# A change to a kernel

A Trainium2 kernel in raw Bass. Each change is traced through the code before it is run; then its result is given, and at the end why.

## The inputs

From the reference program:

~~~python
kernel_name = 'mk_recurrent_d1_jaxref_r8_442af5'
~~~

The reference program's inputs, by name, type and shape:

~~~text
L0_attn_x: float32 [2, 1024, 512]
L0_attn_Wq: float32 [512, 512]
L0_attn_Wkv: float32 [512, 256]
L0_attn_Wo: float32 [512, 512]
L0_attn_bo: float32 [512]
L0_ffn_gate_w: float32 [1376, 512]
L0_ffn_up_w: float32 [1376, 512]
L0_ffn_down_w: float32 [512, 1376]
L0_ffn_gate_a: float32 [16, 512]
L0_ffn_gate_b: float32 [1376, 16]
L0_ffn_up_a: float32 [16, 512]
L0_ffn_up_b: float32 [1376, 16]
L0_ffn_down_a: float32 [16, 1376]
L0_ffn_down_b: float32 [512, 16]
~~~

## The kernel

This version passes the check below. Parts that the changes do not touch are left out, as marked.

~~~python
from contextlib import ExitStack
from itertools import accumulate
import concourse.bass as bass
from concourse import mybir
F32 = mybir.dt.float32
F32R = mybir.dt.float32r
BF16 = mybir.dt.bfloat16
ACT = mybir.ActivationFunctionType
ALU = mybir.AluOpType
AX = mybir.AxisListType
P = 128
C = 512
LOWEST = -3.0e38
DMA = 16
B, T, D, F, R = 2, 1024, 512, 1376, 16
H, G = 32, 8
HD, REP = D // H, H // G
TOK = B * T
KT = D // P
NCH, TT = TOK // C, C // P
NT = TOK // P
NH = -(-F // P)
rows = [min(P, F - P * h) for h in range(NH)]
FULL = F // P
# ... lines 25 to 29 left out
HALF_ROWS = P // 2
BESIDE_ROWS, LR = 32, 96
BT_COLS = [512, 512, F - 1024]
# ... lines 33 to 37 left out
NJ = len(JOBS)
# ... lines 39 to 51 left out
S_BANKS, ST_BANKS = 3, 2
STREAM = []
# ... lines 54 to 61 left out
POSITION = {entry: p for p, entry in enumerate(STREAM)}
# ... lines 63 to 71 left out
KEYS_BLOCK = NBLK - 1
LEADING = [(c, blk) for c in range(2) for blk in (KEYS_BLOCK, 0)]
BESIDE = {2: (0, 1), 3: (1, 1)}
AFTER = [(0, 2), (1, 2), (0, 3), (1, 3)] + [(c, blk) for blk in range(NBLK - 1) for c in (2, 3)]
# ... lines 76 to 86 stand in the diff
    return t - 1 if 1 <= t <= NT // 2 else None
def bank_order():
    for c in range(2):
        for k in range(KT):
            yield "turn", c, k
    for c, blk in LEADING:
        yield "proj", c, blk
    for c in range(2):
        yield "value", c, 0
    for c in BESIDE:
        for k in range(KT):
            yield "turn", c, k
        yield ("proj", *BESIDE[c])
        yield "proj", c, KEYS_BLOCK
        yield "value", c, 0
    for c, blk in AFTER[:SOON]:
        yield "proj", c, blk
    for i in range(2):
        yield "fold", 0, i
    for h in range(NH):
        for c in range(NCH):
            yield "hidden", h, c
            if c == 1:
                if h + 1 < NH:
                    for i in range(2):
                        yield "fold", h + 1, i
# ... lines 113 to 118 stand in the diff
            yield "out", t - 1, 0
# ... lines 120 to 128 stand in the diff
TAIL = TOTAL - LEAD - EARLY - MIDDLE
# ... lines 130 to 136 stand in the diff
        else:
            used, turn = (turn,), 1 - turn
        places[kind, a, b] = used
        prior[kind, a, b] = sorted({last[n] for n in used} - {None})
        for n in used:
            last[n] = u
# ... lines 143 to 160 left out
    for _ in background:
# ... lines 162 to 169 left out
    for kind, n in STREAM:
# ... lines 171 to 180 left out
def matmul_hi_lo(pe, out, lhs_hi, lhs_lo, rhs_hi, rhs_lo, start, stop):
    pe.matmul(out, lhs_hi, rhs_hi, start=start, stop=False)
    pe.matmul(out, lhs_hi, rhs_lo, start=False, stop=False)
    return pe.matmul(out, lhs_lo, rhs_hi, start=False, stop=stop)
def layer(nc, x, Wq, Wkv, Wo, bo, gate_w, up_w, down_w, low_a, low_b, low_a_down, low_b_down, out):
# ... lines 186 to 190 left out
    with ExitStack() as ctx:
        def sbuf(stack, name, shape, dt=F32):
            return stack.enter_context(nc.sbuf_tensor(name, shape, dt))
# ... lines 194 to 197 left out
        def sem(name):
            return ctx.enter_context(nc.semaphore(name))
# ... lines 200 to 214 left out
        ring = sbuf(ctx, "ring", [P, 8, D])
# ... lines 216 to 243 left out
        a_raw = raw_low[:, 0:2 * D].rearrange("p (i n) -> p i n", i=2)
        b_raw = raw_low[:, 2 * D:2 * D + 2 * F].rearrange("p (i n) -> p i n", i=2)
        x_in = ring[:, :, :].rearrange("p (a t) d -> p a t d", a=2)
        with ExitStack() as second:
            dh = sbuf(second, "down_hi", [P, NH, D], F32R)
            dl = sbuf(second, "down_lo", [P, NH, D], F32R)
            woh = sbuf(second, "wo_hi", [P, KT, D], F32R)
# ... lines 251 to 262 stand in the diff
        st = [psum(f"st{i}") for i in range(ST_BANKS)]
        ob = psum("o")
        bank = [psum(f"bank{i}") for i in range(2)]
        id_made = sem("id_made")
# ... lines 267 to 280 left out
        x0_landed = [sem(f"x0_landed{t}") for t in range(TT)]
# ... lines 282 to 306 left out
        hid_stored = [sem(f"hid_stored{i}") for i in range(2)]
        d_hi = sem("d_hi")
        d_lo = sem("d_lo")
        wo_landed = sem("wo_landed")
# ... lines 311 to 320 stand in the diff
        r1_done = sem("r1_done")
        r2_done = sem("r2_done")
        r3_done = sem("r3_done")
        out_stored = [sem(f"out_stored{i}") for i in range(8)]
        loaded = [[sem(f"loaded{i}_{pair}") for pair in range(2)] for i in range(2)]
# ... lines 326 to 335 left out
        exp_done = sem("exp_done")
        masked = sem("masked")
# ... lines 338 to 343 left out
        x_rows = x.rearrange("b t d -> (b t) d").rearrange("(c t p) d -> c p t d", p=P, t=TT)
        x_tiles = x.rearrange("b t d -> (b t) d").rearrange("(n p) d -> n p d", p=P)
# ... lines 346 to 350 left out
        def bank_of(key):
            return (*bank, *sb_, *st, ob)[BANKS[key][0]]
        def wait_filled(engine, key):
            engine.wait_ge(filled, NUMBER[key] + 1)
# ... lines 355 to 360 stand in the diff
                        fold=(w_lo, 2 * a + b + 1), down_fold=(d_lo, a + 1), down=(y_done, a + 1),
                        out=(r1_done, a + 1))[kind],
        def low_down_piece(n):
            src = low_b_down if n == 3 else low_a_down[:, 512 * n:512 * n + BT_COLS[n]]
            return ring[0:LR, (RAW_LOW + n) % 8, 0:src.shape[-1]], src
# ... lines 366 to 371 left out
        def head_rows(h, n):
            return slice(64 * (h % 2), 64 * (h % 2) + n)
        block = ctx.enter_context(nc.Block())
        @block.gpsimd
        def _(pool):
# ... lines 377 to 403 left out
            def finish(h, c):
                hp, n = rows[h], NCH * h + c
                pool.wait_ge(gate_read, n + 1)
                pool.wait_ge(up_read, n + 1)
                pool.tensor_tensor(th[0:hp, n % 2], th[0:hp, n % 2], hid[0:hp, n % 2], ALU.mult).then_inc(tanh_used, 1)
                pool.wait_ge(tanh_used, n + 1)
                pool.tensor_tensor(hid[0:hp, n % 2], th[0:hp, n % 2], hid[0:hp, n % 2], ALU.add).then_inc(hid_done, 1)
            def low_hidden(h, c):
                hp, n = rows[h], NCH * h + c
# ... lines 413 to 416 left out
            def low_context(t):
                pool.wait_ge(ch_done, t + 1)
                pool.tensor_tensor(cl[:, t % 3], cr[:, t % 3], ch[:, t % 3], ALU.subtract).then_inc(cl_done, 1)
# ... lines 420 to 426 left out
            def background():
# ... lines 428 to 441 left out
                for h in range(NH):
                    for c in range(NCH):
                        at = NUMBER_STEPS["hidden", h, c] - STEPS["hidden"] + KT
                        yield at - done
                        done = at
                        if h or c:
                            low_hidden(*divmod(NCH * h + c - 1, NCH))
                        yield STEPS["hidden"] - KT
                        done += STEPS["hidden"] - KT
# ... lines 451 to 461 stand in the diff
                        low_context(context_beside(t))
                    yield STEPS["down"] - LOWER_AT
                    if 1 <= t <= NT // 2:
                        yield STEPS["out"]
                        add(t - 1)
                for t in range(NT // 2, NT):
                    yield STEPS["out"]
                    if t + 2 < NT:
                        low_context(t + 2)
                    add(t)
            interleave(attention(), background())
        @block.sync
        def _(sp):
            def load_x(c):
                if c >= 2:
                    wait_filled(sp, ("turn", c - 2, KT - 1))
                sp.dma_start(x_in[:, c % 2], x_rows[c]).then_inc(x_landed[c % 2], DMA)
            def load_first():
# ... lines 480 to 482 left out
                for h in range(2):
                    sp.dma_start(k[head_rows(h, ROWS), 0, 0:C].bitcast(F32), k_dram[0][:, 0:C]).then_inc(first_loaded[0], DMA)
# ... lines 485 to 487 left out
            def store_projection(c, blk):
# ... lines 489 to 491 left out
                hi, lo = (tile.bitcast(F32) for tile in projected(n))
# ... lines 493 to 499 left out
                for j, part_ in enumerate(parts):
                    sp.dma_start(dst[:, j], part_).then_inc(p_stored[n % 2], DMA)
# ... lines 502 to 506 left out
            def load_raw(n):
                if n in (0, 4):
                    wait_filled(sp, ("turn", 2 + n // 4, KT - 1))
                before = n - 8
                if before >= RAW_DOWN:
                    wait_filled(sp, ("down_fold", before - RAW_DOWN, 0))
                elif before >= RAW_LOW:
                    sp.wait_ge(low_lo, 2 + before - RAW_LOW + 1)
                elif before >= 0:
                    wait_filled(sp, ("fold", *divmod(before, 2)))
                if n < RAW_LOW:
                    h, i = divmod(n, 2)
                    dst, src = ring[0:rows[h], n % 8], raw_weights[i][h * P:h * P + rows[h]]
                elif n < RAW_DOWN:
                    dst, src = low_down_piece(n - RAW_LOW)
                else:
                    h = n - RAW_DOWN
                    dst = ring[:, n % 8].rearrange("p (k h) -> p k h", k=KT)[:, :, 0:rows[h]]
                    src = down_w.rearrange("(k p) h -> p k h", p=P)[:, :, h * P:h * P + rows[h]]
                sp.dma_start(dst, src).then_inc(raw_landed[n % 8], DMA)
# ... lines 527 to 535 left out
            def load_hidden(t):
                if t >= 2:
                    wait_filled(sp, ("down", t - 2, 0))
                else:
                    sp.wait_ge(zero_stored, (B + 2) * DMA)
                    for i in range(2):
                        sp.wait_ge(hid_stored[i], 2 * DMA * NH * NCH // 2)
# ... lines 543 to 545 left out
            def load_out(t):
                b, a, t0 = t // QT, t % QT // TT, t % TT * P
                if t >= 3:
                    wait_filled(sp, ("out", t - 3, 0))
                else:
                    wait_filled(sp, ("hidden", NH - 1, NCH - 1))
                if t % TT == 0:
                    sp.wait_ge(o_stored[a], DMA * (b + 1) * G)
                    sp.wait_ge(r_stored[a], DMA * (b + 1) * G)
                sp.dma_start(cr[:, t % 3], s["o"][b, a, 0:HD, :, t0:t0 + P].rearrange("r (g k) n -> (r g) k n", k=KT))\
                    .then_inc(c_landed[t % 3], DMA)
# ... lines 557 to 565 stand in the diff
            def background():
                for c in range(2):
                    yield KT * STEPS["turn"]
                    load_x(2 + c)
                for c, blk in LEADING:
                    yield STEPS["proj"]
# ... lines 572 to 574 left out
                for c in range(2):
                    yield STEPS["value"]
# ... lines 577 to 593 left out
                for h in range(NH):
                    for c in range(NCH):
# ... lines 596 to 600 left out
                        if c == 1:
                            if h + 1 < NH:
                                for i in range(2):
                                    yield STEPS["fold"]
                                    load_more_raw(2 * (h + 1) + i)
                            yield STEPS["proj"]
                            store_projection(*AFTER[SOON + h])
                for h in range(NH):
                    yield STEPS["down_fold"]
                    load_more_raw(RAW_DOWN + h)
                    if h == 2:
                        sp.dma_start(wo[:, :, :], Wo.rearrange("(p k) n -> p k n", k=KT)).then_inc(wo_landed, DMA)
                        sp.dma_start(bias[:, :], bo.rearrange("(o n) -> o n", o=1).to_broadcast((P, D)))\
                            .then_inc(wo_landed, DMA)
                    if h == 3:
                        store_hidden(NCH * NH - 1)
# ... lines 617 to 629 stand in the diff
                        load_hidden(t + 2)
                    if 2 <= t < 2 + NT // 2:
                        store_out(t - 2)
                    if 12 <= t < 15:
                        load_out(t - 4)
                    if 1 <= t <= NT // 2:
                        yield STEPS["out"]
                for t in range(NT // 2, NT):
                    yield STEPS["out"]
                    if t + 3 < NT:
# ... lines 640 to 647 stand in the diff
                    if n == LOAD and i + 1 < N:
                        g = i + 1
                        blk = g % G // 2
                        newest = max(projection(c, part_) for c, part_ in (
# ... lines 652 to 672 left out
                    for p in entries_due(i, n):
                        kind, m = STREAM[p]
# ... lines 675 to 699 left out
            for t in range(TT):
                sp.dma_start(x_in[:, 0, t], x_tiles[t]).then_inc(x0_landed[t], DMA)
# ... lines 702 to 721 left out
            for i in range(8):
                sp.wait_ge(out_stored[i], DMA * NT // 8)
        @block.tensor
        def _(pe):
# ... lines 726 to 730 left out
            def turn_x(c, kt):
                pe.wait_ge(xn_ready, c + 1)
                out_ = take_bank(("turn", c, kt))
                for t in range(TT):
                    mm = pe.transpose(out_[:, t * P:(t + 1) * P], x_in[:, c % 2, t, kt * P:(kt + 1) * P], ident[:, :])
                mm.then_inc(filled, 1)
                yield STEPS["turn"]
            def project(c, blk):
# ... lines 739 to 746 left out
                out_ = take_bank(("proj", c, blk))
                for kt in range(KT):
# ... lines 749 to 752 left out
                    mm = matmul_hi_lo(pe, out_[:, :], lh, ll, xh[:, c, kt], xl[:, c, kt], kt == 0, kt == KT - 1)
                    if kt == KT - 1:
                        mm.then_inc(filled, 1)
                    yield 1
            def value(c):
                pe.wait_ge(xT_copied, KT * (c + 1))
                out_ = take_bank(("value", c, 0))
                for t in range(TT):
                    for kt in range(KT):
                        mm = pe.matmul(out_[:, t * P:(t + 1) * P], xT[:, c % 2, kt, t * P:(t + 1) * P],
                                       wkv[:, kt, :, 1], start=kt == 0, stop=kt == KT - 1)
                    if t == TT - 1:
                        mm.then_inc(filled, 1)
                    yield 1
            def fold(h, i):
                n = 2 * h + i
                hp = rows[h]
                pe.wait_ge(raw_landed[n % 8], DMA * (n // 8 + 1))
                pe.wait_ge(low_lo, 2)
                out_ = take_bank(("fold", h, i))
# ... lines 773 to 776 left out
                for kt in range(KT):
                    mm = pe.matmul(out_[:, kt * P:kt * P + hp], a_gu[:, i, kt * P:(kt + 1) * P],
                                   bT[:, i, h * P:h * P + hp], start=False, stop=kt == KT - 1, skip_group_check=True)
                mm.then_inc(filled, 1)
                yield 1
            def hidden(h, c):
                hp = rows[h]
# ... lines 784 to 786 left out
                for cross in range(2):
                    if cross:
                        pe.wait_ge(crossed, NCH * h + c + 1)
                    for kt in range(KT):
                        for w_, x_ in ((wh, xh), (wl, xh), (wh, xl)):
                            for odd in range(2):
                                i = odd ^ cross
                                half = head_rows(odd, HALF_ROWS)
                                mm = pe.matmul(bank[i][0:hp, :], w_[half, h % 2, i, kt, 0:hp], x_[half, c, kt],
                                               start=not cross and kt == 0 and w_ is wh and x_ is xh,
                                               stop=cross == 1 and kt == KT - 1 and x_ is xl)
                        if kt == KT - 1:
                            mm.then_inc(filled if cross else crossed, 1)
                        yield 1
            def fold_down(h):
                n = RAW_DOWN + h
                hp = rows[h]
                pe.wait_ge(raw_landed[n % 8], DMA * (n // 8 + 1))
                pe.wait_ge(low_lo, 6)
                out_ = take_bank(("down_fold", h, 0))
                for kt in range(KT):
                    pe.matmul(out_[0:hp, kt * P:(kt + 1) * P],
                              ring[:, n % 8].rearrange("p (k h) -> p k h", k=KT)[:, kt, 0:hp], ident[:, :],
                              is_transpose=True, start=kt == 0, stop=False, skip_group_check=True)
                yield 1
# ... lines 812 to 835 stand in the diff
            def background():
                pe.wait_ge(id_made, 2)
                for c in range(2):
                    for kt in range(KT):
# ... lines 840 to 842 left out
                for c in range(2):
                    yield from value(c)
                for c in BESIDE:
# ... lines 846 to 849 left out
                    yield from value(c)
                for c, blk in AFTER[:SOON]:
                    yield from project(c, blk)
                for i in range(2):
                    yield from fold(0, i)
                for h in range(NH):
                    for c in range(NCH):
                        yield from hidden(h, c)
                        if c == 1:
                            if h + 1 < NH:
                                for i in range(2):
                                    yield from fold(h + 1, i)
# ... lines 862 to 867 stand in the diff
                        yield from output(t - 1)
                for t in range(NT // 2, NT):
                    yield from output(t)
            def wait_score_bank(p):
                if p >= S_BANKS:
                    kind, n = STREAM[p - S_BANKS]
                    pe.wait_ge(s_read if kind == "unit" else m_copied, n + 1)
            def score_pair(n):
                g, w = divmod(n, NU)
                h, a, (qt, k0, wd, _, _) = UNIT[w]
# ... lines 878 to 885 left out
                for odd in range(2):
                    wait_score_bank(p + odd)
                for odd in range(2):
                    half = head_rows(odd, HALF_ROWS)
                    pe.matmul(sb_[(p + odd) % S_BANKS][:, 0:wd], q[half, g % 2, h // 2, qt * P:(qt + 1) * P],
                              k[half, g % 2, k0:k0 + wd], start=True, stop=True).then_inc(s_done, 1)
# ... lines 892 to 896 left out
            def scores_t(i, n):
# ... lines 898 to 903 left out
                for kt, q0, q1, col in JOBS[j]:
                    for odd in range(2):
                        half = head_rows(odd, HALF_ROWS)
                        mm = pe.matmul(st[odd][:, col:col + q1 - q0], k[half, i % 2, kt * P:(kt + 1) * P],
                                       q[half, i % 2, h // 2, q0:q1], start=True, stop=True)
                        if kt == JOBS[j][-1][0]:
                            mm.then_inc(st_done, 1)
            def context(job):
# ... lines 912 to 920 left out
                for kt, q0, q1, col in JOBS[j]:
                    for h in range(REP):
                        mm = pe.matmul(ob[32 * h:32 * h + 2 * HD, q0 % C:q0 % C + q1 - q0],
# ... lines 924 to 926 left out
                mm.then_inc(pv_done, 1)
            def attention():
                for i, n in rounds():
                    if 0 <= i < N and n % 2 == 0:
                        scores_t(i, n)
                    for p in entries_due(i, n):
                        kind, m = STREAM[p]
# ... lines 934 to 938 left out
                    last = NJ * i + j - 1
# ... lines 940 to 945 left out
        def _(act):
# ... lines 947 to 949 left out
            def round_x(c, kt):
                key = ("turn", c, kt)
                wait_filled(act, key)
                nc.scalar.activation(xh[:, c, kt], bank_of(key)[:, :], ACT.Copy).then_inc(xT_hi, 1)
            def copy_x(c, kt):
                if c >= 2:
                    wait_filled(act, ("value", c - 2, 0))
                else:
                    act.wait_ge(xT_lo, KT * c + kt + 1)
                nc.scalar.activation(xT[:, c % 2, kt], bank_of(("turn", c, kt))[:, :], ACT.Copy).then_inc(xT_copied, 1)
            def round_query_weights(blk):
                cols = slice(blk * P, (blk + 1) * P)
                act.wait_ge(wq_landed, DMA)
                nc.scalar.activation(wqh[:, :, cols], wq[:, :, cols], ACT.Copy).then_inc(wq_hi, 1)
            def split_projection(c, blk):
                key = ("proj", c, blk)
                n = projection(c, blk)
                wait_filled(act, key)
                if n >= 4:
                    act.wait_ge(p_stored[n % 2], 3 * DMA * (n // 2))
                nc.scalar.activation(projected(n)[0], bank_of(key)[:, :], ACT.Copy).then_inc(p_hi, 1)
            def copy_value(c):
                key = ("value", c, 0)
                wait_filled(act, key)
                if c >= 2:
                    act.wait_ge(v_stored[c % 2], DMA)
                nc.scalar.activation(vs[:, c % 2].rearrange("p g t e -> p t g e"),
                                     bank_of(key)[:, :].rearrange("p (t g e) -> p t g e", t=TT, g=G),
                                     ACT.Copy).then_inc(v_copied, 1)
            def split_low_b():
                act.wait_ge(low_landed, 2 * DMA)
                nc.scalar.activation(bT[:, :, :], b_raw, ACT.Copy).then_inc(low_hi, 1)
            def split_low_a():
# ... lines 983 to 985 left out
                nc.scalar.activation(a_gu[:, :, :], a_raw, ACT.Copy).then_inc(low_hi, 1)
            def split_low_down(n):
                raw = RAW_LOW + n
                if n == 0:
                    wait_filled(act, ("fold", NH - 1, 1))
                act.wait_ge(raw_landed[raw % 8], DMA * (raw // 8 + 1))
                nc.scalar.activation(low_down_split(n), low_down_piece(n)[0], ACT.Copy).then_inc(low_hi, 1)
            def split_weight(h, i):
                key = ("fold", h, i)
                hp = rows[h]
                wait_filled(act, key)
                nc.scalar.activation(wh[:, h % 2, i, :, 0:hp],
                                     bank_of(key)[:, :].rearrange("p (k h) -> p k h", k=KT)[:, :, 0:hp],
                                     ACT.Copy).then_inc(w_hi, 1)
            def read_gate(h, c):
                key = ("hidden", h, c)
                hp = rows[h]
                n = NCH * h + c
                wait_filled(act, key)
                if n:
                    act.wait_ge(up_read, n)
                nc.scalar.activation(gs[0:hp], bank[0][0:hp, :], ACT.Copy, scale=0.5).then_inc(gate_copied, 1)
                if n >= 2:
                    act.wait_ge(hid_stored[n % 2], 2 * DMA * (n // 2))
                nc.scalar.activation(th[0:hp, n % 2], bank[0][0:hp, :], ACT.Tanh, scale=0.5).then_inc(gate_read, 1)
            def split_down(h):
                key = ("down_fold", h, 0)
                wait_filled(act, key)
                nc.scalar.activation(dh[0:rows[h], h], bank_of(key)[0:rows[h], :], ACT.Copy).then_inc(d_hi, 1)
            def split_wo(kb):
                act.wait_ge(wo_landed, 2 * DMA)
                nc.scalar.activation(woh[:, kb], wo[:, kb], ACT.Copy).then_inc(wo_hi, 1)
            def split_hidden(n):
# ... lines 1019 to 1030 stand in the diff
                    wait_filled(act, ("out", t - 3, 0))
                nc.scalar.activation(ch[:, t % 3], cr[:, t % 3], ACT.Copy).then_inc(ch_done, 1)
            def background():
                root(0)
                act.wait_ge(wk_landed, DMA)
                nc.scalar.activation(wkh[:, :, :, :], wkv[:, :, :, 0], ACT.Copy).then_inc(wk_hi, 1)
                for kt in range(KT):
                    yield STEPS["turn"]
# ... lines 1039 to 1041 left out
                for kt in range(KT):
                    yield STEPS["turn"]
# ... lines 1044 to 1078 left out
                for h in range(NH):
                    for c in range(NCH):
# ... lines 1081 to 1083 left out
                        if h == NH - 1:
                            split_low_down(c)
                        yield STEPS["hidden"] - KT
                        read_gate(h, c)
                        if c == 1:
                            if h + 1 < NH:
                                for i in range(2):
                                    yield STEPS["fold"]
                                    split_weight(h + 1, i)
                            yield STEPS["proj"]
                            split_projection(*AFTER[SOON + h])
                for h in range(NH):
                    yield STEPS["down_fold"]
# ... lines 1097 to 1116 stand in the diff
                        split_context(t + 2)
            def exponential(i, n):
                j, h = divmod(n, REP)
                job, at = NJ * i + j, SLOTS * i + n
# ... lines 1121 to 1128 left out
                nc.scalar.activation(prob[:, job % 3, h, 0:JOB_COLS[j]], st[at % ST_BANKS][:, 0:JOB_COLS[j]], ACT.Exp,
                                     scale=float(HD) ** -0.5).then_inc(exp_done, 1)
            def copy_max(n):
# ... lines 1132 to 1135 left out
                nc.scalar.activation(neg_rows[:, a], sb_[POSITION["turn", n] % S_BANKS][0:REP * QT, 0:P],
                                     ACT.Copy).then_inc(m_copied, 1)
            def copy_context(g, a):
# ... lines 1139 to 1143 left out
                nc.scalar.activation(o_sb[:, a], ob[:, :], ACT.Copy).then_inc(o_copied, 1)
            def attention():
                for i, n in rounds():
                    if 0 <= i < N:
                        exponential(i, n)
                    for p in entries_due(i, n):
                        kind, m = STREAM[p]
# ... lines 1151 to 1158 left out
        def _(dve):
# ... lines 1160 to 1186 left out
            def low_x(c, kt):
                dve.wait_ge(xT_hi, KT * c + kt + 1)
                dve.tensor_tensor(xl[:, c, kt], bank_of(("turn", c, kt))[:, :], xh[:, c, kt], ALU.subtract).then_inc(xT_lo, 1)
            def low_projection(c, blk):
                key = ("proj", c, blk)
                n = projection(c, blk)
                hi, lo = projected(n)
# ... lines 1194 to 1196 left out
                dve.tensor_tensor(lo, bank_of(key)[:, :], hi, ALU.subtract).then_inc(p_lo, 1)
            def low_of_low(n, part_, raw, at):
                dve.wait_ge(low_hi, n + 1)
                dve.tensor_tensor(part_[at], raw[at], part_[at], ALU.subtract).then_inc(low_lo, 1)
# ... lines 1201 to 1205 left out
            def low_weight(h, i):
                key = ("fold", h, i)
                hp = rows[h]
                dve.wait_ge(w_hi, 2 * h + i + 1)
                dve.tensor_tensor(wl[:, h % 2, i, :, 0:hp],
                                  bank_of(key)[:, :].rearrange("p (k h) -> p k h", k=KT)[:, :, 0:hp],
                                  wh[:, h % 2, i, :, 0:hp], ALU.subtract).then_inc(w_lo, 1)
            def read_up(h, c):
                hp = rows[h]
                n = NCH * h + c
                wait_filled(dve, ("hidden", h, c))
# ... lines 1217 to 1222 left out
                dve.tensor_tensor(hid[0:hp, n % 2], bank[1][0:hp, :], gs[0:hp], ALU.mult).then_inc(up_read, 1)
            def low_down(h):
                key = ("down_fold", h, 0)
                hp = rows[h]
                dve.wait_ge(d_hi, h + 1)
                dve.tensor_tensor(dl[0:hp, h], bank_of(key)[0:hp, :], dh[0:hp, h], ALU.subtract).then_inc(d_lo, 1)
# ... lines 1229 to 1240 stand in the diff
                dve.tensor_tensor(cr[:, t % 3], cr[:, t % 3], rr[:, t % 3], ALU.mult).then_inc(cn_done, 1)
# ... lines 1242 to 1251 stand in the diff
            def background():
                layernorm(0)
                layernorm(1)
                for c in range(2):
                    for kt in range(KT):
                        yield STEPS["turn"]
                        low_x(c, kt)
                layernorm(2)
                for c, blk in LEADING:
                    yield STEPS["proj"]
# ... lines 1262 to 1280 left out
                for h in range(NH):
                    for c in range(NCH):
                        yield KT
                        if h == NH - 1:
                            low_of_low_down(c)
                        yield STEPS["hidden"] - KT
                        read_up(h, c)
                        if c == 1:
                            if h + 1 < NH:
                                for i in range(2):
                                    yield STEPS["fold"]
                                    low_weight(h + 1, i)
                            yield STEPS["proj"]
                            low_projection(*AFTER[SOON + h])
# ... lines 1295 to 1314 stand in the diff
                    if t + 2 < NT:
                        normalise(t + 2)
                    combine(t)
            def maximum(n):
# ... lines 1319 to 1321 left out
                h, _, (qt, _, wd, dst, diagonal) = UNIT[n % NU]
                bank_ = sb_[POSITION["unit", n] % S_BANKS]
                dve.wait_ge(s_done, n + 1)
                if diagonal:
                    ins = dve.tensor_tensor_reduce(junk[:, n % S_BANKS, 0:wd], bank_[:, 0:wd], mask[:, C - wd:C], 1.0, LOWEST,
                                                   ALU.add, ALU.max, part[:, h, qt, dst:dst + 1])
# ... lines 1328 to 1347 left out
            def attention():
                for i, n in rounds():
                    for p in entries_due(i, n):
                        kind, m = STREAM[p]
# ... lines 1352 to 1387 left out
~~~

## The check

Each version is built for the chip and then run in the instruction-level simulator with its race detector on. The run must end, and the outputs must be finite and agree with the reference within bounds. A version can fail by a data race, a semaphore race, a deadlock, NaN or inf, wrong values, a read of memory that it has not written, or a refusal by the build. The simulator fills memory that was never written with NaN and refuses most reads of bytes that still belong to an earlier tile. The race detector takes semaphore waits and drains, with what follows from them, as order. Queue order serves between TensorE's matmuls and transposes, except in the row-tile case below; on another engine it does not order a compute instruction's write after an earlier compute instruction's read, whatever the distance. It also counts as data races, when nothing orders them, two engines on one PSUM bank and 32-partition quadrant, reads included; two matmuls from different row tiles of one tiling mode into one bank and quadrant; and two Pool instructions in which different Q7 cores both read or both write the same 16 partitions, the cores being counted from each operand's start partition. A wait on an engine's compute instruction covers its earlier compute instructions. Most reads of SBUF or PSUM bytes last written under another tensor's name are refused, padding included.

## Change 1, to the kernel above

~~~diff
--- before.py
+++ after.py
@@ -76,11 +76,16 @@
 PROJECTED = LEADING + [p for c in BESIDE for p in (BESIDE[c], (c, KEYS_BLOCK))] + AFTER
 RAW_LOW, RAW_DOWN = 2 * NH, 2 * NH + 4
 RAWS = RAW_DOWN + NH
-STEPS = dict(turn=1, proj=KT, value=TT, fold=2, hidden=2 * KT, down_fold=2, down=NH, out=KT)
+REST = 2
+STEPS = dict(turn=1, proj=KT, value=TT, fold=2, hidden=2 * KT, down_fold=2, rest=REST, down=NH + 1, out=KT)
+SPLIT_DOWN, SPLIT_OUT = 12, NT // 2
 FIRST_HIDDEN = 6
 SOON = 1
 LOAD_AT, NORMALISE_AT, ROUND_AT, LOWER_AT = 5, 2, 4, 6
 WO_STEPS = 2
+TANH_AT, GATE_AT = 2, 4
+def alone(t):
+    return t < SPLIT_DOWN and not 1 <= t <= NT // 2
 def context_beside(t):
     if t >= NT - 2:
         return NT // 2 + t - (NT - 2)
@@ -113,6 +118,7 @@
                 yield "proj", *AFTER[SOON + h]
     for h in range(NH):
         yield "down_fold", h, 0
+    yield "rest", 0, 0
     for t in range(NT):
         yield "down", t, 0
         if 1 <= t <= NT // 2:
@@ -120,9 +126,9 @@
     for t in range(NT // 2, NT):
         yield "out", t, 0
 KEYS = list(bank_order())
-NUMBER = {key: u for u, key in enumerate(KEYS)}
+NUMBER = {key: u for u, key in enumerate(key for key in KEYS if key[0] != "rest")}
 NUMBER_STEPS = dict(zip(KEYS, accumulate(STEPS[kind] for kind, *_ in KEYS)))
-TOTAL = sum(STEPS[kind] for kind, *_ in NUMBER)
+TOTAL = sum(STEPS[kind] for kind, *_ in KEYS)
 LEAD = sum(STEPS[kind] for (kind, *_), u in NUMBER.items() if u <= NUMBER["proj", 1, 0])
 EARLY = NUMBER_STEPS["fold", 0, 1] - FIRST_HIDDEN - LEAD
 MIDDLE = SLOTS * N
@@ -130,7 +136,9 @@
 def bank_places():
     last, turn, places, prior = [None] * 8, 0, {}, {}
     for u, (kind, a, b) in enumerate(KEYS):
-        if kind == "hidden":
+        if kind == "rest":
+            continue
+        if kind == "hidden" or kind == "down" and a < SPLIT_DOWN or kind == "out" and a < SPLIT_OUT:
             used = (0, 1)
         elif u < 8:
             used = (u,)
@@ -251,12 +259,13 @@
             wo, wol = in_place(second, "wo", [P, KT, D], "_lo")
             bias = sbuf(second, "bias", [P, D])
             yt = sbuf(second, "y_tanh", [P, D])
+            yb = sbuf(second, "y", [P, D])
             hin = sbuf(second, "hid_in", [P, 2, 2, NH, P], F32R)
             cr, cl = in_place(second, "ctx", [P, 3, KT, P], "_lo")
             rr = sbuf(second, "inv_sums", [P, 3, KT, P])
             ch = sbuf(second, "ctx_hi", [P, 3, KT, P], F32R)
             r1 = sbuf(second, "r1", [P, D])
-            xt = sbuf(second, "x_again", [P, 6, D])
+            xt = sbuf(second, "x_again", [P, 5, D])
         def psum(name):
             return ctx.enter_context(nc.psum_tensor(name, [P, C], F32))
         sb_ = [psum(f"s{i}") for i in range(S_BANKS)]
@@ -311,10 +320,15 @@
         wo_hi = sem("wo_hi_done")
         wo_lo = sem("wo_lo_done")
         hin_landed = [sem(f"hin_landed{i}") for i in range(2)]
+        d_zero = sem("d_zero")
+        y_half = sem("y_half")
+        y_sum = sem("y_sum")
+        r_half = sem("r_half")
+        r_bias = sem("r_bias")
         yt_done = sem("yt_done")
         y_done = sem("y_done")
         c_landed = [sem(f"c_landed{i}") for i in range(3)]
-        x_again = [sem(f"x_again{i}") for i in range(6)]
+        x_again = [sem(f"x_again{i}") for i in range(5)]
         cn_done = sem("cn_done")
         ch_done = sem("ch_done")
         cl_done = sem("cl_done")
@@ -355,6 +369,10 @@
         def projection(c, blk):
             return PROJECTED.index((c, blk))
         def read_out(kind, a, b):
+            if kind == "down" and a < SPLIT_DOWN:
+                return (y_half, a + 1), (y_sum, a + 1)
+            if kind == "out" and a < SPLIT_OUT:
+                return (r_half, a + 1), (r1_done, a + 1)
             if kind == "hidden":
                 return (gate_read, NCH * a + b + 1), (up_read, NCH * a + b + 1)
             return dict(turn=(xT_copied, KT * a + b + 1), proj=(p_lo, (kind == "proj" and projection(a, b)) + 1), value=(v_copied, a + 1),
@@ -451,11 +469,11 @@
                         finish(h, c)
                 yield 2 * STEPS["down_fold"]
                 low_hidden(NH - 1, NCH - 1)
-                yield (NH - 2) * STEPS["down_fold"]
+                yield (NH - 2) * STEPS["down_fold"] + STEPS["rest"]
                 def add(t):
-                    pool.wait_ge(x_again[t % 6], DMA * (t // 6 + 1))
+                    pool.wait_ge(x_again[t % 5], DMA * (t // 5 + 1))
                     pool.wait_ge(r2_done, t + 1)
-                    pool.tensor_tensor(ring[:, t % 8], ring[:, t % 8], xt[:, t % 6], ALU.add).then_inc(r3_done, 1)
+                    pool.tensor_tensor(ring[:, t % 8], ring[:, t % 8], xt[:, t % 5], ALU.add).then_inc(r3_done, 1)
                 for t in range(NT):
                     yield LOWER_AT
                     if context_beside(t) is not None:
@@ -557,9 +575,9 @@
                 sp.dma_start(rr[:, t % 3], s["r"][b, a, :, t0:t0 + P].rearrange("(o g k) n -> o g k n", o=1, k=KT)
                              .to_broadcast((HD, G, KT, P))).then_inc(c_landed[t % 3], DMA)
             def load_again(t):
-                if t >= 6:
-                    sp.wait_ge(r3_done, t - 5)
-                sp.dma_start(xt[:, t % 6], x_tiles[t]).then_inc(x_again[t % 6], DMA)
+                if t >= 5:
+                    sp.wait_ge(r3_done, t - 4)
+                sp.dma_start(xt[:, t % 5], x_tiles[t]).then_inc(x_again[t % 5], DMA)
             def store_out(t):
                 sp.wait_ge(r3_done, t + 1)
                 sp.dma_start(out_tiles[t], ring[:, t % 8]).then_inc(out_stored[t % 8], DMA)
@@ -617,13 +635,14 @@
                     if h == 5:
                         load_hidden(0)
                         load_hidden(1)
+                yield STEPS["rest"]
                 load_out(0)
                 load_again(0)
                 for t in range(NT):
                     yield LOAD_AT
                     if t + 1 < NT // 2:
                         load_out(t + 1)
-                    if t + 1 < NT - 2:
+                    if t + 1 < NT - 3:
                         load_again(t + 1)
                     yield STEPS["down"] - LOAD_AT
                     if t + 2 < NT:
@@ -640,8 +659,8 @@
                         load_out(t + 3)
                     if t > NT // 2:
                         store_out(t - 1)
-                    if t < NT // 2 + 2:
-                        load_again(t + 6)
+                    if t < NT // 2 + 3:
+                        load_again(t + 5)
                 store_out(NT - 1)
             def attention():
                 for i, n in rounds():
@@ -812,24 +831,39 @@
                 pe.matmul(out_[0:hp, :], a_d[:, h * P:h * P + hp], bT_d[:, :], start=False, stop=True,
                           skip_group_check=True).then_inc(filled, 1)
                 yield 1
+            def split_product(products, first, last):
+                for n, (lhs, rhs) in enumerate(products):
+                    for odd in range(2):
+                        half = head_rows(odd, HALF_ROWS)
+                        mm = pe.matmul(bank[odd][:, :], lhs[half], rhs[half], start=first and n == 0,
+                                       stop=last and n == len(products) - 1)
+                return mm
             def down(t):
-                pe.wait_ge(d_lo, NH)
+                if t == 0:
+                    pe.wait_ge(d_lo, NH)
+                    pe.wait_ge(d_zero, 2)
                 pe.wait_ge(hin_landed[t % 2], DMA * (t // 2 + 1))
                 out_ = take_bank(("down", t, 0))
                 for h in range(NH):
-                    hp = rows[h]
-                    mm = matmul_hi_lo(pe, out_[:, :], hin[0:hp, t % 2, 0, h], hin[0:hp, t % 2, 1, h], dh[0:hp, h], dl[0:hp, h],
-                                      h == 0, h == NH - 1)
+                    hi, lo = (hin[:, t % 2, j, h] for j in range(2))
+                    if t < SPLIT_DOWN:
+                        mm = split_product([(hi, dh[:, h]), (hi, dl[:, h]), (lo, dh[:, h])], h == 0, h == NH - 1)
+                    else:
+                        mm = matmul_hi_lo(pe, out_[:, :], hi, lo, dh[:, h], dl[:, h], h == 0, h == NH - 1)
                     if h == NH - 1:
                         mm.then_inc(filled, 1)
                     yield 1
+                yield STEPS["down"] - NH
             def output(t):
                 pe.wait_ge(wo_lo, KT)
                 pe.wait_ge(cl_done, t + 1)
                 out_ = take_bank(("out", t, 0))
                 for kb in range(KT):
-                    mm = matmul_hi_lo(pe, out_[:, :], ch[:, t % 3, kb], cl[:, t % 3, kb], woh[:, kb], wol[:, kb],
-                                      kb == 0, kb == KT - 1)
+                    hi, lo = ch[:, t % 3, kb], cl[:, t % 3, kb]
+                    if t < SPLIT_OUT:
+                        mm = split_product([(hi, woh[:, kb]), (hi, wol[:, kb]), (lo, woh[:, kb])], kb == 0, kb == KT - 1)
+                    else:
+                        mm = matmul_hi_lo(pe, out_[:, :], hi, lo, woh[:, kb], wol[:, kb], kb == 0, kb == KT - 1)
                     if kb == KT - 1:
                         mm.then_inc(filled, 1)
                     yield 1
@@ -862,6 +896,7 @@
                             yield from project(*AFTER[SOON + h])
                 for h in range(NH):
                     yield from fold_down(h)
+                yield STEPS["rest"]
                 for t in range(NT):
                     yield from down(t)
                     if 1 <= t <= NT // 2:
@@ -1019,12 +1054,26 @@
                 hp = rows[n // NCH]
                 act.wait_ge(hid_done, n + 1)
                 nc.scalar.activation(hid_h[0:hp, n % 2], hid[0:hp, n % 2], ACT.Copy).then_inc(hid_hi, 1)
+            def copy_half_y(t):
+                wait_filled(act, ("down", t, 0))
+                if t:
+                    act.wait_ge(y_done, t)
+                nc.scalar.activation(yb[:, :], bank[1][:, :], ACT.Copy).then_inc(y_half, 1)
             def tanh_y(t):
                 key = ("down", t, 0)
-                wait_filled(act, key)
+                if t < SPLIT_DOWN:
+                    act.wait_ge(y_sum, t + 1)
+                else:
+                    wait_filled(act, key)
                 if t:
                     act.wait_ge(y_done, t)
-                nc.scalar.activation(yt[:, :], bank_of(key)[:, :], ACT.Tanh, scale=0.5).then_inc(yt_done, 1)
+                src = yb if t < SPLIT_DOWN else bank_of(key)
+                nc.scalar.activation(yt[:, :], src[:, :], ACT.Tanh, scale=0.5).then_inc(yt_done, 1)
+            def copy_half_out(t):
+                wait_filled(act, ("out", t, 0))
+                if t:
+                    act.wait_ge(r2_done, t)
+                nc.scalar.activation(r1[:, :], bank[1][:, :], ACT.Copy).then_inc(r_half, 1)
             def split_context(t):
                 act.wait_ge(cn_done, t + 1)
                 if t >= 3:
@@ -1097,20 +1146,31 @@
                     split_down(h)
                     if h == 1:
                         split_hidden(NCH * NH - 1)
+                yield STEPS["rest"]
                 for t in range(NT):
                     if t == 0:
                         for kb in range(KT):
                             yield WO_STEPS
                             split_wo(kb)
-                        yield STEPS["down"] - KT * WO_STEPS
+                        yield NH - KT * WO_STEPS
                     else:
-                        yield ROUND_AT
+                        yield TANH_AT
+                        if alone(t - 1):
+                            tanh_y(t - 1)
+                        yield ROUND_AT - TANH_AT
                         if context_beside(t) is not None:
                             split_context(context_beside(t))
-                        yield STEPS["down"] - ROUND_AT
-                    tanh_y(t)
+                        yield NH - ROUND_AT
+                    if t < SPLIT_DOWN:
+                        copy_half_y(t)
+                    else:
+                        tanh_y(t)
+                    yield STEPS["down"] - NH
                     if 1 <= t <= NT // 2:
-                        yield STEPS["out"]
+                        yield 1
+                        tanh_y(t)
+                        yield STEPS["out"] - 1
+                        copy_half_out(t - 1)
                 for t in range(NT // 2, NT):
                     yield STEPS["out"]
                     if t + 2 < NT:
@@ -1229,12 +1289,17 @@
             def low_wo(kb):
                 dve.wait_ge(wo_hi, kb + 1)
                 dve.tensor_tensor(wol[:, kb], wo[:, kb], woh[:, kb], ALU.subtract).then_inc(wo_lo, 1)
+            def add_half_y(t):
+                dve.wait_ge(y_half, t + 1)
+                dve.tensor_tensor(yb[:, :], bank[0][:, :], yb[:, :], ALU.add).then_inc(y_sum, 1)
             def gate_y(t):
                 key = ("down", t, 0)
                 dve.wait_ge(yt_done, t + 1)
+                if t < SPLIT_DOWN:
+                    dve.wait_ge(y_sum, t + 1)
                 if t >= 8:
                     dve.wait_ge(out_stored[t % 8], DMA)
-                dve.scalar_tensor_tensor(out=ring[:, t % 8], in0=yt[:, :], scalar=1.0, in1=bank_of(key)[:, :],
+                dve.scalar_tensor_tensor(out=ring[:, t % 8], in0=yt[:, :], scalar=1.0, in1=(yb if t < SPLIT_DOWN else bank_of(key))[:, :],
                                          op0=ALU.add, op1=ALU.mult).then_inc(y_done, 1)
             def normalise(t):
                 dve.wait_ge(c_landed[t % 3], 2 * DMA * (t // 3 + 1))
@@ -1242,10 +1307,16 @@
             def combine(t):
                 key = ("out", t, 0)
                 wait_filled(dve, key)
-                if t:
+                if t < SPLIT_OUT:
+                    dve.wait_ge(r_half, t + 1)
+                    dve.tensor_tensor(r1[:, :], bank[0][:, :], r1[:, :], ALU.add).then_inc(r1_done, 1)
+                    dve.wait_ge(r1_done, t + 1)
+                    dve.tensor_tensor(r1[:, :], r1[:, :], bias[:, :], ALU.add).then_inc(r_bias, 1)
+                    dve.wait_ge(r_bias, t + 1)
+                else:
                     dve.wait_ge(r2_done, t)
-                dve.tensor_tensor(r1[:, :], bank_of(key)[:, :], bias[:, :], ALU.add).then_inc(r1_done, 1)
-                dve.wait_ge(r1_done, t + 1)
+                    dve.tensor_tensor(r1[:, :], bank_of(key)[:, :], bias[:, :], ALU.add).then_inc(r1_done, 1)
+                    dve.wait_ge(r1_done, t + 1)
                 dve.wait_ge(y_done, t + 1)
                 dve.scalar_tensor_tensor(out=ring[:, t % 8], in0=r1[:, :], scalar=0.5, in1=ring[:, t % 8],
                                          op0=ALU.mult, op1=ALU.mult).then_inc(r2_done, 1)
@@ -1295,20 +1366,32 @@
                 for h in range(NH):
                     yield STEPS["down_fold"]
                     low_down(h)
+                for part_ in (dh, dl):
+                    dve.memset(part_[rows[-1]:P, FULL].bitcast(F32), 0.0).then_inc(d_zero, 1)
+                yield STEPS["rest"]
                 for t in range(NT):
                     if t == 0:
                         for kb in range(KT):
                             yield WO_STEPS
                             low_wo(kb)
-                        yield STEPS["down"] - KT * WO_STEPS
+                        yield NH - KT * WO_STEPS
                     else:
                         yield NORMALISE_AT
                         if context_beside(t) is not None:
                             normalise(context_beside(t))
-                        yield STEPS["down"] - NORMALISE_AT
-                    gate_y(t)
+                        yield GATE_AT - NORMALISE_AT
+                        if alone(t - 1):
+                            gate_y(t - 1)
+                        yield NH - GATE_AT
+                    if t < SPLIT_DOWN:
+                        add_half_y(t)
+                    else:
+                        gate_y(t)
+                    yield STEPS["down"] - NH
                     if 1 <= t <= NT // 2:
-                        yield STEPS["out"]
+                        yield 2
+                        gate_y(t)
+                        yield STEPS["out"] - 2
                         combine(t - 1)
                 for t in range(NT // 2, NT):
                     yield STEPS["out"]
~~~

### Trace

1. Hunks, in order.
- Constants: `REST = 2`; `down=NH + 1` (12 steps); `SPLIT_DOWN` 12, `SPLIT_OUT` 8; `alone`.
- `bank_order` yields `"rest"` after the down folds; `NUMBER` drops it, `TOTAL` counts it, and `bank_places` skips it. Down tiles 0 to 11 and out tiles 0 to 7 take banks (0, 1).
- SBUF: `yb` [P, 512] is added; `xt` goes from 6 slots to 5.
- Semaphores: `d_zero`, `y_half`, `y_sum`, `r_half`, `r_bias` are added; `x_again` loses one.
- `read_out` returns two pairs for split tiles.
- Pool and sync use modulo 5 and yield `rest`.
- PE: `split_product`, full-height `hin`/`dh`/`dl` operands, `rest`.
- ACT: `copy_half_y`, `copy_half_out`, moved `tanh_y`.
- DVE: `add_half_y`, two-stage `combine`, two memsets, moved `gate_y`.

2. Does the extra key upset the numbering? `NUMBER` counts only keys with a `filled` increment, so `wait_filled` thresholds stay right. `last[n] = u` is a position in `KEYS`, which includes rest. `take_bank` (lines 726-730) is not printed. An index into `KEYS` is consistent with `enumerate(KEYS)`. `continue` leaves `places` without rest, and nobody asks for it.

3. Do the step counts agree across engines? PE down: 11 yields of 1, then `yield STEPS["down"] - NH` = 1, total 12. ACT t=0: 8 + 3 + 1 = 12; t>0: 2 + 2 + 7 + 1 = 12; out: 1 + 3. DVE t=0: 8 + 3 + 1; t>0: 2 + 2 + 7 + 1 = 12; out: 2 + 2. Pool: 6 + 6, and rest is added to its long yield. Sync: 5 + 7. All five agree, and `TOTAL` sums the same table.

4. Is every tile activated once? ACT runs `copy_half_y` for t = 0..11. `tanh_y(0)` comes at t=1, since `alone(0)` is true. Tiles 1..8 come inside `if 1 <= t <= NT // 2`. Tiles 9, 10, 11 come at t = 10, 11, 12 through `alone`. Tiles 12..15 come in the else branch. `gate_y` follows the same list, in ascending order, so `y_done` and `yt_done` thresholds t+1 mean what they say.

5. Is `yb` safe? ACT writes it after `y_done >= t`, which means `gate_y(t-1)` has read it. That gate waited `yt_done`, so the tanh read is over too. DVE adds in place after `y_half >= t+1`; tanh and gate wait `y_sum >= t+1`. The ACT-to-ACT pair, tanh reading and the next copy writing, is closed by `act.wait_ge(y_done, t)`, not by queue order.

6. Is `r1` safe? `copy_half_out(t)` waits `r2_done >= t`, so the previous combine has read `r1`. DVE waits `r_half`, adds bank 0, waits `r1_done`, adds bias, waits `r_bias`, then reads. At t=8 the else branch waits `r2_done` 8, so combine 7 has finished. Bias is ordered through `wo_lo`'s chain: `wo_hi` follows `wo_landed` 2*DMA.

7. Do two engines meet on a PSUM bank? In a split tile ACT reads only `bank[1]` and DVE only `bank[0]`. The next user is PE: out 0 waits `y_half` 2 and `y_sum` 2; down 2 waits `r_half` 1 and `r1_done` 1; down 12 inherits down 11 and waits 12 and 12. Tiles 12 onwards read one bank by tanh, then gate, ordered by `yt_done`, and `y_done` releases it. Each operand pair has at most one PSUM input.

8. Do row tiles collide? The Trainium skill's PSUM page says different row tiles may not share a bank at once. `bank[odd]` gives row tile 0 only bank 0 and row tile 1 only bank 1. At down 0, banks 0 and 1 were last written by the down folds, whose reading is awaited through `d_lo`. The increment sits on the last matmul, the odd one. The TensorE page says matmuls complete in program order, so it covers the even one. `start` is set once per bank, at h = 0, n = 0, so each bank's sum is whole.

9. Full-height operands at h = 10: rows[10] = 96, so partitions 96 to 127 are newly read. For `dh`/`dl` the memsets write `part_[96:128, 10]`, and PE waits `d_zero` 2 at t=0. DVE has already passed `d_hi` 11, which orders it after the ACT and PE work that preceded the splits. Partition start 96 is a quadrant start. Who writes `hin[96:128, ..., 10]`? The DMA lines 543-545 are left out. `load_hidden` waits `zero_stored (B + 2) * DMA`, which a load of unpadded rows would not need; this points to zero rows in the scratch tensor being loaded with the rest. No printed line contradicts it.

10. Is the shifted layout safe? `yb` adds 2 KiB and `xt` drops 2 KiB, so the total is unchanged and the new `xt` slots lie on old slots 1..5. `hin` reaches 2 KiB into the old context area. Its load waits all `hid_stored`, hence the last hidden tile, which is the condition `load_out(0)` waits for. `yb` covers the start of old `hin`, and is written after `filled` of down 0, which follows `hin_landed`. What earlier tensors occupy these bytes is in omitted lines.

11. `xt` with 5 slots: `load_again(t)` waits `r3_done >= t - 4`, the finish of `add(t-5)` on that slot. Loads are 0, then 1..12 at t = 0..11, then 13, 14, 15 at tail t = 8, 9, 10: every tile once. `x_again[t % 5]` reaches DMA*(t//5+1), and no two loads of a slot are in flight together.

12. Is there a deadlock? At t=1: ACT tanh(0) needs `y_sum` 1, DVE gate(0) needs that tanh, ACT copy(1) needs `y_done` 1, and DVE add(1) needs that copy. The queues list them in this order. Out 0 then waits `y_sum` 2, issued at step 11 of 12. Middle, t=5: tanh 5, gate 5, `copy_half_out(4)` needs `r2_done` 4 from the previous iteration, and combine 4 needs `y_done` 5. DVE issues gate 5 before it. At t=12: tanh 11, gate 11, then tanh 12. Load 13 at tail t=8 waits add 8, which needs only out 8. `gate_y(8)` needs store 0, issued at t=2. Down t+1 after out t-1 waits immediately on readers placed at that same step, as hidden tiles wait on `up_read`; no queue item in between points back.

13. Nothing printed fails. The riskiest access is the read of the last 32 partitions at h = 10: `dh`/`dl` are closed by `pe.wait_ge(d_zero, 2)`, and `hin` by the load behind `zero_stored`, whose DMA itself is unseen. The next risk is the overlay shift. The forecast is that the version passes.

Verdict before the run: it passes the check (chance of passing: 79 in 100).

### Result

The version passed the check. It also gave the right result on a Trainium2 chip.

## Why change 1 passed

A near version failed with a data race:

~~~text
RaceCondition: Serialization hazard (Pool instruction with Q7 core 6 writing SBUF partitions 96-111 then Pool instruction with Q7 core 0 writing SBUF partitions 96-111): the earlier instruction is Pool instruction #249 and engine Pool is only synchronized with Pool instructions through #248 when the current instruction issues; two Q7 cores both reading, or both writing, the same 16 SBUF partitions at the same time can corrupt data and hang the Pool engine (seen on trn2 hardware). Make the Pool engine wait for the earlier instruction's completion before it issues the current one.
Earlier instruction:
[cut]
~~~

From that version to this one:

~~~diff
--- before.py
+++ after.py
@@ -470,6 +470,4 @@
                 yield 2 * STEPS["down_fold"]
                 low_hidden(NH - 1, NCH - 1)
-                for part_ in (dh, dl):
-                    pool.memset(part_[rows[-1]:P, FULL].bitcast(F32), 0.0).then_inc(d_zero, 1)
                 yield (NH - 2) * STEPS["down_fold"] + STEPS["rest"]
                 def add(t):
@@ -1369,4 +1367,6 @@
                     yield STEPS["down_fold"]
                     low_down(h)
+                for part_ in (dh, dl):
+                    dve.memset(part_[rows[-1]:P, FULL].bitcast(F32), 0.0).then_inc(d_zero, 1)
                 yield STEPS["rest"]
                 for t in range(NT):
~~~

The new full-height operands make `down` read rows 96 to 127 of `dh` and `dl` in the last block, where `rows[-1]` is 96, so those rows must be zeroed. Here `dve.memset(part_[rows[-1]:P, FULL].bitcast(F32), 0.0).then_inc(d_zero, 1)` does it on the Vector engine, and `pe.wait_ge(d_zero, 2)` orders the reads.

The near version issued the same two memsets as `pool.memset`. The rule comes from the check and the message: Q7 cores are counted from the operand's start partition. An operand starting at 96 gives partitions 96-111 to core 0, while a Pool operand starting at 0 gives them to core 6. The message says core 6 wrote them in Pool instruction #249, then core 0, with Pool synchronized only through #248. The later instruction is one of the two memsets: core 0 reaches partitions 96-111 only from an operand that starts there, and nothing but the memsets differs between the versions. The earlier one is cut from the message; it is not `low_hidden(NH - 1, NCH - 1)` if that writes only its 96 rows, and is likely a full-height Pool instruction from left-out lines. A Vector instruction uses no Q7 core, and the printed Pool operands without an explicit higher start begin at partition 0.

Bank reuse holds because `read_out` makes PE wait for both half readers, and each row tile keeps its own bank.

The trace in hindsight. The forecast was right. Step 9 decided it, with `d_zero`; it never asked why the engine of the memsets matters, which is what the near version got wrong.

Step 12 is false in "which needs only out 8": add 8 also waits `x_again[3]` at 2*DMA, and its `r2_done` 9 comes from a combine that waits `y_done` 9 and `r2_done` 8. All of these are issued earlier, so no deadlock follows. In the same step, the `y_done` 5 that combine 4 needs comes from gate 4, issued an iteration earlier; gate 5, which the step names, raises it to 6.

The `hin` padding in step 9 was inferred from `zero_stored`, with the load left out, and step 10 left the earlier owners of the bytes open. The result settles that neither fails the check.

To carry over. When operands are widened to full height and a padding fill starting at partition 96 is added, check which engine issues it: on Pool its cores are counted from 96, so a preceding full-height Pool write starting at 0 reaches the same partitions from another core, which is a hazard unless its completion is waited for.
